# A change to a kernel

A Trainium2 kernel in raw Bass. Each change is traced through the code before it is run; then its result is given, and at the end why.

## The inputs

The reference program's inputs, by name, type and shape:

~~~text
L0_attn_x: float32 [8, 512, 128]
L0_attn_Wq: float32 [128, 128]
L0_attn_Wk: float32 [128, 128]
L0_attn_Wv: float32 [128, 128]
L0_ffn_gate_w: float32 [32, 128]
L0_ffn_e_bias: float32 [32]
L0_ffn_up_w: float32 [32, 64, 128]
L0_ffn_down_w: float32 [32, 128, 64]
L0_ffn_shared_up_w: float32 [256, 128]
L0_ffn_shared_down_w: float32 [128, 256]
~~~

## The kernel

This version passes the check below. Parts that the changes do not touch are left out, as marked.

~~~python
from contextlib import ExitStack
import concourse.bass as bass
import numpy as np
from concourse import mybir
F32 = mybir.dt.float32
F32R = mybir.dt.float32r
BF16 = mybir.dt.bfloat16
ALU = mybir.AluOpType
ACT = mybir.ActivationFunctionType
AXX, AXXYZ = mybir.AxisListType.X, mybir.AxisListType.XYZ
P = 128
B, T, D = 8, 512, 128
TT = T // P
NT = B * TT
H, HD = 16, 8
QUAD = 4
NQ = H // QUAD
NE, EI = 32, 64
SI = 256
NG, GE = 8, 4
TOPG, TOPK = 4, 6
ROUTED_SCALE = 2.5
SLICES = NE * EI // P
EPS = P // EI
NSH = SI // P
# ... lines 26 to 32 left out
COPIES = 4
ROWS = COPIES * HD
MAX_PARTS = 3
TILES = TT * QUAD
# ... lines 37 to 39 left out
STORES = 8
LOADS = 2
MAXES = MAX_PARTS
# ... lines 43 to 49 stand in the diff
SC_AT = {}
DOWN_AT = {u: [] for u in range(UNITS)}
def place_scores():
    at = TILES + FIRST_AHEAD
# ... lines 54 to 61 stand in the diff
            at += n
            left -= n
    assert at == TILES * STEPS
# ... lines 65 to 75 left out
def build(nc, x, wqT, wkT, wvT, gateT, e_bias, upT, down, shared_upT, shared_down, rope, ident_d,
          expert_rows, head_rows, out):
    ctx = ExitStack()
    with ctx:
        def sb(name, shape, dt=F32):
            return ctx.enter_context(nc.sbuf_tensor(name, shape, dt))
        def sem(name):
            return ctx.enter_context(nc.semaphore(name))
# ... lines 84 to 86 left out
        xnT = sb("xnT", [P, B * T])
        wq = sb("wq", [P, D]); wk = sb("wk", [P, D]); wv = sb("wv", [P, D])
        gate = sb("gate", [P, NE]); ebias = sb("ebias", [P, NE])
# ... lines 90 to 103 stand in the diff
        v_aug = sb("v_aug", [P, 2, TT, H, VW])
        probs = sb("probs", [P, 2, QUAD, T])
        relu = sb("relu", [P, RELUS, T])
        gated = sb("gated", [P, 2, T])
        g = sb("g", [P, 2, T])
        sh = sb("sh", [P, NSH, T])
# ... lines 110 to 120 left out
        sig = sb("sig", [P, NT, NE])
# ... lines 122 to 125 left out
        msk = sb("msk", [P, TT, NE + 2]); etop = sb("etop", [P, TT, 8]); emark = sb("emark", [P, TT, NE + 2])
        wsum = sb("wsum", [P, 2, TT]); junk = sb("junk", [P, 1])
        bank = [ctx.enter_context(nc.psum_tensor(n, [P, 512], F32))
# ... lines 129 to 147 stand in the diff
        n_step = sem("n_step"); n_cut = sem("n_cut"); m_turned = sem("m_turned"); m_ready = sem("m_ready")
        t_done = sem("t_done"); probs_ready = sem("probs_ready")
        pv_done = sem("pv_done"); att_ready = sem("att_ready"); att_turned = sem("att_turned")
        rec_ready = sem("rec_ready"); atty_ready = sem("atty_ready")
        v_done = sem("v_done"); v_ready = sem("v_ready")
        gate_turned = sem("gate_turned")
        up_done = sem("up_done"); relu_ready = sem("relu_ready")
        gated_ready = sem("gated_ready"); g_ready = sem("g_ready")
        sh_done = sem("sh_done"); sh_relu = sem("sh_relu"); sh_ready = sem("sh_ready")
        down_done = sem("down_done"); shdown_done = sem("shdown_done")
# ... lines 158 to 176 stand in the diff
        def rows_of(h):
            return slice(h * ROWS, (h + 1) * ROWS)
        def max_rows_of(h):
# ... lines 180 to 183 left out
        def x_of(i):
            return x_first[:, i * TT:(i + 1) * TT, :] if i < FIRST_X else x_next[:]
        def proj_b(i, w):
            return st_b[w] if i == 0 else (pv_b, acc_b)[w] if i == 1 else up_b
        def wait(eng, semaphore, count):
            if count > 0:
                eng.wait_ge(semaphore, count)
        def cut_max(own, eng, s):
            own.wait_ge(s_read, (s + 1) * TILES)
            wait(own, m_turned, s)
            src = nmax[:, s % 2, :]
            eng.tensor_copy(n_parts[:, 0, :], src).then_inc(n_step, 1)
            own.wait_ge(n_step, s * MAX_PARTS + 1)
            eng.tensor_tensor(n_rest[:], src, n_parts[:, 0, :], ALU.subtract).then_inc(n_step, 1)
            own.wait_ge(n_step, s * MAX_PARTS + 2)
            eng.tensor_copy(n_parts[:, 1, :], n_rest[:]).then_inc(n_step, 1)
            own.wait_ge(n_step, s * MAX_PARTS + 3)
            eng.tensor_tensor(n_parts[:, 2, :], n_rest[:], n_parts[:, 1, :], ALU.subtract).then_inc(n_cut, 1)
        block = ctx.enter_context(nc.Block())
        @block.sync
        def _(sp):
            def load_x(i):
                if i > FIRST_X:
                    sp.wait_ge(xn_ready, i - 1)
                sp.dma_start(x_of(i), x[i * T:(i + 1) * T, :].rearrange("(t p) d -> p t d", p=P)).then_inc(x_ld[i], 16)
            def store_rows(b, w, heads, done):
                dram, copies = ((q_dram, Q_COPIES), (k_dram, K_COPIES))[w]
                t_at = slice(b * T, (b + 1) * T)
                for part, ready in ((0, hi_ready), (1, lo_ready)):
                    sp.wait_ge(ready, b * 2 + w + 1)
                    for c in copies[part]:
                        sp.dma_start(dram[heads, c, :, t_at],
                                     qk_parts[heads.start * HD:heads.stop * HD, w, part, :].bitcast(F32)).then_inc(done, 16)
            def store_parts(b):
                for w in range(2):
                    store_rows(b, w, slice(0, H), stored)
            def load_stack(b, j):
# ... lines 221 to 228 stand in the diff
                    sp.dma_start(stacks[:, j, w, :].bitcast(F32),
                                 dram[j * QUAD:(j + 1) * QUAD, :, :, t_at].rearrange("h c d t -> (h c d) t")
                                 ).then_inc(st_ld[j], 16)
            def load_max(s):
                sp.wait_ge(m_ready, s + 1)
                wait(sp, t_done, (s - 1) * TILES)
                for k in range(MAX_PARTS):
                    sp.dma_start(m_rows[k::ROWS, s % 2, :].rearrange("h (q t) -> h q t", t=P),
                                 m_parts[k * TILES:(k + 1) * TILES, :]).then_inc(m_ld[s % NQ], 16)
            def store_gates(b):
                sp.wait_ge(gT_ready, b + 1)
                sp.dma_start(gate_dram[b * NE:(b + 1) * NE, :], gT[:]).then_inc(gate_stored, 16)
            def load_gates(group):
                b, j = group // NQ, group % NQ
# ... lines 243 to 249 stand in the diff
                    sp.dma_start(gate_at[e * EI:(e + 1) * EI, group % RING, :, :],
                                 gate_dram[b * NE:(b + 1) * NE, :].rearrange("(j n e) t -> j e n t", n=GATES, e=EPS)[j, e]
                                 .partition_broadcast(EI)).then_inc(gate_ld[group % RING], 16)
            def load_residual(b):
                wait(sp, sum_ready, b)
                sp.dma_start(x_res[:], x[b * T:(b + 1) * T, :].rearrange("(t p) d -> p t d", p=P)
                             ).then_inc(x_res_ld, 16)
            def store_y(b):
                sp.wait_ge(y_ready, b + 1)
                sp.dma_start(out[b * T:(b + 1) * T, :].rearrange("(t p) d -> p t d", p=P),
# ... lines 260 to 284 stand in the diff
            for s in range(STEPS):
                b, j = s // NQ, s % NQ
                if s + 1 < STEPS:
# ... lines 288 to 302 left out
                if b + 1 < B:
                    sp.wait_ge(t_done, (s + 1) * TILES)
                    load_stack(b + 1, j)
            store_y(B - 1)
            sp.wait_ge(y_stored, B * 16)
        @block.gpsimd
        def _(pool):
            def set_v(i):
# ... lines 311 to 320 stand in the diff
                v, inv, p0, t0 = (ln[:, k, at] for k in range(4))
                step = [first]
                def then(ins):
                    step[0] += 1
                    ins.then_inc(ln_step, 1)
                    pool.wait_ge(ln_step, step[0])
                pool.wait_ge(var_ready, batches[-1] + 1)
                then(nc.gpsimd.tensor_scalar(v, mv[:, at, 1], 1.0, EPS_LN, ALU.mult, ALU.add))
                then(nc.gpsimd.tensor_tensor(p0, v, half[:, 0:n], ALU.pow))
                then(nc.gpsimd.tensor_tensor(t0, p0, p0, ALU.mult))
                then(nc.gpsimd.tensor_tensor(inv, t0, v, ALU.mult))
                then(nc.gpsimd.tensor_scalar(t0, inv, -0.5, 1.5, ALU.mult, ALU.add))
                then(nc.gpsimd.tensor_tensor(inv, p0, t0, ALU.mult))
            def normalise(i, tiles):
                if i < FIRST_X:
                    pool.wait_ge(x_ld[i], 16)
                if tiles[0] == 0:
                    wait(pool, xnT_psum, i - 1)
                for k in tiles:
                    t = i * TT + k
                    last = nc.gpsimd.tensor_scalar(xn[:, i % 2, k, :], x_of(i)[:, k, :], mv[:, t, 0:1], ln[:, 1, t:t + 1],
                                                   ALU.subtract, ALU.mult)
                    if k == TT - 1:
# ... lines 344 to 354 stand in the diff
                    nc.gpsimd.tensor_copy(qk_parts[:, w, 0, :], src).then_inc(hi_ready, 1)
                else:
                    pool.wait_ge(hi_ready, b * 2 + w + 1)
                    nc.gpsimd.tensor_tensor(qk_parts[:, w, 1, :], src, qk_parts[:, w, 0, :].bitcast(F32),
                                            ALU.subtract).then_inc(lo_ready, 1)
# ... lines 360 to 373 left out
            def finish(b):
                pool.wait_ge(sum_ready, b + 1)
                pool.wait_ge(atty_ready, (b + 1) * NQ)
                wait(pool, y_stored, b * 16)
                nc.gpsimd.tensor_tensor(y[:, 1, :], y[:, 0, :], att_y[:].rearrange("p t j c -> p (t j c)"),
                                        ALU.add).then_inc(y_ready, 1)
# ... lines 380 to 400 stand in the diff
                if kt == CUT_KT - 1 and NQ < q + 1 < STEPS:
                    cut_max(pool, nc.gpsimd, q + 1)
# ... lines 403 to 405 left out
                    split(b + 2, SPLIT_UNIT.index(n))
                if n in SQUARE_UNIT and b + 1 < B:
# ... lines 408 to 414 stand in the diff
            finish(B - 1)
# ... lines 416 to 432 stand in the diff
                if b < 2:
                    act.wait_ge(v_set, 2 * b + 2)
                wait(act, pv_done, (b - 1) * SLICES)
                nc.scalar.activation(v_aug[:, b % 2, :, :, 0:HD],
                                     up_b[:].rearrange("p (t h d) -> p t h d", t=TT, h=H), ACT.Copy).then_inc(v_ready, 1)
# ... lines 438 to 444 stand in the diff
                    act.wait_ge(m_ld[(s - 1) % NQ], ((s - 1) // NQ + 1) * (MAXES * 16))
                nc.scalar.activation(m_parts[:], up_b[0:MAX_PARTS * TILES, 0:P], ACT.Copy).then_inc(m_ready, 1)
            def gate_out(b):
                act.wait_ge(gate_turned, b + 1)
                wait(act, gate_stored, b * 16)
                nc.scalar.activation(gT[:, :], up_b[0:NE, :], ACT.Copy).then_inc(gT_ready, 1)
# ... lines 451 to 455 left out
            def relu_out(u):
                act.wait_ge(up_done, u + 1)
                wait(act, g_ready, u - RELUS + 1)
                nc.scalar.activation(relu[:, u % RELUS, :], up_b[:], ACT.Relu).then_inc(relu_ready, 1)
            def att_evac(q):
                act.wait_ge(pv_done, (q + 1) * TT)
                wait(act, att_turned, q)
# ... lines 463 to 484 stand in the diff
                    relu_out(u - 1)
                exponent(u, 0)
# ... lines 487 to 495 left out
                if b + 1 < B:
                    if n == V_UNIT and b:
                        v_out(b + 1)
                    if n in SH_UNIT:
                        shared_relu(b + 1, SH_UNIT.index(n))
# ... lines 501 to 509 stand in the diff
                    if n == LOGIT_UNIT:
                        logits_out(b + 2)
# ... lines 512 to 516 left out
        def _(dve):
            done = [0]
            def then(ins):
                done[0] += 1
                ins.then_inc(link, 1)
                dve.wait_ge(link, done[0])
            def stats_of(i):
                dve.wait_ge(x_ld[i], 16)
                at = i * TT if i < FIRST_X else 0
                for t in range(TT):
                    last = nc.vector.bn_stats(stats[:, at + t, :], x_of(i)[:, t, :])
                then(last)
            def moments(i):
                at = i * TT if i < FIRST_X else 0
                for t in range(TT):
                    last = nc.vector.bn_aggr(mv[:, i * TT + t, :], stats[:, at + t, :])
                return last
            def invert_first():
# ... lines 535 to 538 left out
                then(nc.vector.tensor_tensor(l4[2], l4[3], l4[1], ALU.add))
                then(nc.vector.tensor_scalar(l4[3], l4[2], 0.5, None, ALU.mult))
# ... lines 541 to 571 stand in the diff
                if piece == 0:
# ... lines 573 to 579 stand in the diff
                    nc.vector.tensor_tensor(pr(1), e4[:, :, :, 0], e4[:, :, :, 1], ALU.min)
                    nc.vector.tensor_tensor(pr(2), e4[:, :, :, 2], e4[:, :, :, 3], ALU.max)
# ... lines 582 to 588 left out
                elif piece == 2:
                    for t in range(TT):
                        last = nc.vector.max(out=gtop[:, t, :], in_=gsc[:, t, 0:NG])
                    then(last)
                    then(nc.vector.memset(gtop[:, :, TOPG:], LOW))
                elif piece == 3:
                    for t in range(TT):
                        last = nc.vector.match_replace(out=gmark[:, t, :], in_to_replace=gtop[:, t, :],
# ... lines 597 to 603 left out
                elif piece == 5:
                    for t in range(TT):
                        last = nc.vector.max(out=etop[:, t, :], in_=msk[:, t, 0:NE])
                    then(last)
                    then(nc.vector.memset(etop[:, :, TOPK:], LOW))
                elif piece == 6:
                    for t in range(TT):
                        last = nc.vector.match_replace(out=emark[:, t, :], in_to_replace=etop[:, t, :],
# ... lines 612 to 618 left out
                elif piece == 8:
                    then(nc.vector.reciprocal(wsum[:, 0, :], wsum[:, 1, :]))
                    then(nc.vector.tensor_scalar(wsum[:, 1, :], wsum[:, 0, :], ROUTED_SCALE, None, ALU.mult))
                    wait(dve, gate_turned, b)
# ... lines 623 to 629 stand in the diff
                if i == 0:
                    wait(dve, n_cut, s - 1)
                at = max_column(i)
                nc.vector.tensor_reduce(out=nmax[:, s % 2, at:at + 1], in_=sc_b[tile % SC_BANKS][:],
                                        op=ALU.max, axis=AXX, negate=True).then_inc(s_read, 1)
            def att_out(q):
# ... lines 636 to 642 left out
                nc.vector.tensor_tensor(att_y[:, :, j, :].rearrange("p t (h d) -> p t h d", d=HD),
                                        a4[:, :, 0:HD].rearrange("p (t h) d -> p t h d", h=QUAD),
                                        rec[:].rearrange("p (t h) -> p t h", h=QUAD).unsqueeze(3)
                                        .to_broadcast([P, TT, QUAD, HD]), ALU.mult).then_inc(atty_ready, 1)
            def add_residual(b):
                dve.wait_ge(x_res_ld, (b + 1) * 16)
                dve.wait_ge(down_done, (b + 1) * SLICES)
# ... lines 650 to 677 stand in the diff
                if n == SUM_UNIT and b:
                    add_residual(b - 1)
# ... lines 680 to 687 left out
                if b + FIRST_X < B:
                    if n == STATS_UNIT:
                        stats_of(b + FIRST_X)
                    if n == AGGR_UNIT:
# ... lines 692 to 698 stand in the diff
                if n in end and b + 1 < B:
                    route(b + 1, end[n])
            att_out(STEPS - 1)
            add_residual(B - 1)
# ... lines 703 to 726 stand in the diff
                    m = nc.tensor.matmul(up_b[:, t * NE:(t + 1) * NE], xnT[:, i * T + t * P:i * T + (t + 1) * P], gate[:],
                                         start=True, stop=True)
# ... lines 729 to 734 left out
            def shared_up(b, i):
                nc.tensor.matmul(up_b[:], sup[:, i * P:(i + 1) * P], xnT[:, b * T:(b + 1) * T],
                                 start=True, stop=True).then_inc(sh_done, 1)
# ... lines 738 to 742 left out
            def max_transpose(s):
# ... lines 744 to 746 left out
                nc.tensor.matmul(up_b[0:MAX_PARTS * TILES, 0:P], n_parts[:].rearrange("p k c -> p (k c)"),
                                 ident_b[:], start=True, stop=True).then_inc(m_turned, 1)
            def att_transpose(q):
                pe.wait_ge(att_ready, q + 1)
                for t in range(TT):
                    m = nc.tensor.transpose(up_b[:, t * P:(t + 1) * P], att_sb[:, t * P:(t + 1) * P], ident[:])
                m.then_inc(att_turned, 1)
# ... lines 754 to 764 stand in the diff
            def weights_max(u, h):
                j, kt = u // TT % NQ, u % TT
                if kt == 0 and h == 0:
# ... lines 768 to 775 stand in the diff
            def weights_product(u, h):
                j, kt = u // TT % NQ, u % TT
                nc.tensor.matmul(st_b[h % 2][:], stacks[rows_of(h), j, 1, kt * P:(kt + 1) * P],
                                 stacks[rows_of(h), j, 0, :], start=False, stop=True).then_inc(t_done, 1)
# ... lines 780 to 786 left out
            def pv(u):
                b, j, kt = u // SLICES, u // TT % NQ, u % TT
# ... lines 789 to 810 left out
            def shared_down(b, i):
                pe.wait_ge(sh_ready, b * NSH + i + 1)
                down_slice(sh[:, i, :], sdn[:, i, :], False, False).then_inc(shdown_done, 1)
            def expert_up(u):
                b, n, kt, q = u // SLICES, u % SLICES, u % TT, u // TT
# ... lines 816 to 824 left out
                if b + 1 < B:
                    if n == V_UNIT and b:
                        pe.wait_ge(v_ready, b + 2)
                    if n in SH_UNIT:
                        pe.wait_ge(sh_relu, (b + 1) * NSH + SH_UNIT.index(n) + 1)
# ... lines 830 to 888 stand in the diff
                if u:
                    pv(u - 1)
                wait(pe, relu_ready, u)
# ... lines 892 to 899 left out
                if b + 1 < B:
                    if n == V_UNIT and b:
                        make_v(b + 1)
                    if n in SH_UNIT:
                        shared_up(b + 1, SH_UNIT.index(n))
# ... lines 905 to 913 stand in the diff
                    if n == LOGIT_UNIT:
# ... lines 915 to 923 stand in the diff
                    for i in range(NSH):
                        shared_down(0, i)
# ... lines 926 to 933 left out
def kernel(L0_attn_x, L0_attn_Wq, L0_attn_Wk, L0_attn_Wv, L0_ffn_gate_w, L0_ffn_e_bias, L0_ffn_up_w,
# ... lines 935 to 942 left out
    rope = np.tile(np.stack([turn / np.sqrt(HD), turn], axis=1).reshape(2 * B, HD).T, (H, 1)).astype(np.float32)
# ... lines 944 to 969 left out
~~~

## The check

Each version is built for the chip and then run in the instruction-level simulator with its race detector on. The run must end, and the outputs must be finite and agree with the reference within bounds. A version can fail by a data race, a semaphore race, a deadlock, NaN or inf, wrong values, a read of memory that it has not written, or a refusal by the build. The simulator fills memory that was never written with NaN and refuses most reads of bytes that still belong to an earlier tile. The race detector takes semaphore waits and drains, with what follows from them, as order. Queue order serves between TensorE's matmuls and transposes, except in the row-tile case below; on another engine it does not order a compute instruction's write after an earlier compute instruction's read, whatever the distance. It also counts as data races, when nothing orders them, two engines on one PSUM bank and 32-partition quadrant, reads included; two matmuls from different row tiles of one tiling mode into one bank and quadrant; and two Pool instructions in which different Q7 cores both read or both write the same 16 partitions, the cores being counted from each operand's start partition. A wait on an engine's compute instruction covers its earlier compute instructions. Most reads of SBUF or PSUM bytes last written under another tensor's name are refused, padding included.

## Change 1, to the kernel above

~~~diff
--- before.py
+++ after.py
@@ -43,7 +43,7 @@
 LAG, FIRST_LAG = 2, 6
 SC_BANKS = 3
 AHEAD = 12
-FIRST_AHEAD = 4
+FIRST_AHEAD = 6
 FIRST_X = 3
 LN_STEPS = 6
 SC_HEAD = (2, 3, 0, 1)
@@ -54,8 +54,8 @@
     for u in range(UNITS):
         due = min(TILES * (u // TT + 1) + AHEAD + (u % TT + 1) * QUAD, TILES * STEPS)
         left = max(0, due - at)
-        if u < TT:
-            left = min(left, QUAD + 2)
+        if u < 2 * TT:
+            left = min(left, QUAD + 1)
         for couple in range(2):
             n = -(-left // (2 - couple))
             SC_AT[u, couple] = list(range(at, at + n))
@@ -90,14 +90,15 @@
         up = sb("up", [P, NE * EI]); dn = sb("dn", [P, SLICES, D])
         sup = sb("sup", [P, SI]); sdn = sb("sdn", [P, NSH, D])
         fac = sb("fac", [P, 2 * B])
-        w_rows = sb("w_rows", [P, 2, P]); low_fac = sb("low_fac", [P, 2]); low_row = sb("low_row", [P, 2])
-        ident = sb("ident", [P, P])
+        w_rows = sb("w_rows", [P, 2, 2, P]); low_fac = sb("low_fac", [P, 2]); low_row = sb("low_row", [P, 2])
+        sign_fac = sb("sign_fac", [P, 2]); low_part = sb("low_part", [P, 2, T])
+        ident = sb("ident", [P, P]); blank = sb("blank", [P, P]); blank_out = sb("blank_out", [P, 1])
         gate_at = sb("gate_at", [P, RING, GATES, T])
         x_first = gate_at[:].rearrange("p r g t -> p (r g t)").rearrange("p (n d) -> p n d", d=D)
         x_next = sb("x_next", [P, TT, D]); xn = sb("xn", [P, 2, TT, D])
         stats = sb("stats", [P, TT * FIRST_X, 6]); mv = sb("mv", [P, NT, 2])
         ln = sb("ln", [P, 4, NT]); half = sb("half", [P, NT])
-        qk32 = sb("qk32", [P, 2, B * T])
+        qk32 = sb("qk32", [P, 2, 2, T])
         stacks = sb("stacks", [P, NQ, 2, T], F32R)
         qk_parts = sb("qk_parts", [P, 2, 2, T], F32R)
         x_res = sb("x_res", [P, TT, D])
@@ -129,19 +130,22 @@
                 for n in ("sc0", "sc1", "sc2", "st0", "st1", "pv", "upb", "acc")]
         sc_b, st_b, pv_b, up_b, acc_b = bank[0:SC_BANKS], bank[3:5], bank[5], bank[6], bank[7]
         x_ld = [sem(f"x_ld{i}") for i in range(B)]
-        id_ld = sem("id_ld"); w_ld = sem("w_ld"); w2_ld = sem("w2_ld"); x_res_ld = sem("x_res_ld")
+        id_ld = sem("id_ld"); w_ld = sem("w_ld"); w2_ld = sem("w2_ld")
+        up_ld = sem("up_ld"); dn_ld = sem("dn_ld"); x_res_ld = sem("x_res_ld")
         st_ld = [sem(f"st_ld{j}") for j in range(NQ)]
         m_ld = [sem(f"m_ld{j}") for j in range(NQ)]
         gate_ld = [sem(f"gate_ld{i}") for i in range(RING)]
-        stored_1 = sem("stored_1"); stored_2 = sem("stored_2"); stored = sem("stored")
+        stored_2 = sem("stored_2"); stored = sem("stored")
         gate_stored = sem("gate_stored"); y_stored = sem("y_stored")
         ones_ready = sem("ones_ready"); half_ready = sem("half_ready"); v_set = sem("v_set")
         ident_ready = sem("ident_ready"); rows_ready = sem("rows_ready"); low_ready = sem("low_ready")
+        blank_ready = sem("blank_ready"); sigmoid_set = sem("sigmoid_set"); exp_set = sem("exp_set")
         link = sem("link"); var_ready = sem("var_ready"); std_ready = sem("std_ready"); ln_step = sem("ln_step")
         xn_first = sem("xn_first"); xn_ready = sem("xn_ready"); xnT_psum = sem("xnT_psum"); xnT_ready = sem("xnT_ready")
+        xnT_half = sem("xnT_half")
         logit_psum = sem("logit_psum"); exp_ready = sem("exp_ready"); sig_ready = sem("sig_ready")
         route_step = sem("route_step"); gates_ready = sem("gates_ready"); gT_ready = sem("gT_ready")
-        rows_psum = sem("rows_psum"); stack_low = sem("stack_low"); stack_set = sem("stack_set")
+        rows_psum = sem("rows_psum"); rows_high = sem("rows_high"); stack_set = sem("stack_set"); stack_1 = sem("stack_1")
         proj_ready = sem("proj_ready"); qk32_ready = sem("qk32_ready")
         hi_ready = sem("hi_ready"); lo_ready = sem("lo_ready")
         s_done = sem("s_done"); s_read = sem("s_read")
@@ -158,19 +162,20 @@
         sum_ready = sem("sum_ready"); y_ready = sem("y_ready")
         ATT_KT, MAX_KT, CUT_KT = 1, 2, 1
         X_UNIT, V_UNIT, Q_UNIT, K_UNIT, SH_UNIT, GATE_UNIT, LOGIT_UNIT = 0, 3, 4, 8, (7, 11), 12, 15
-        V1_UNIT, GATE0_UNIT = 1, 3
+        V1_UNIT, GATE0_UNIT, X2_UNIT, Q2_UNIT = 0, 4, 1, 3
         SHDOWN_UNIT = (4, 6)
         SQUARE_UNIT, SPLIT_UNIT = (7, 15), (5, 6, 9, 10)
         SUM_UNIT, Y_UNIT = 2, 3
         STATS_UNIT, AGGR_UNIT, LN_UNIT, NORM_UNIT = 10, 11, 11, (12, 13, 14, 14)
         ROUTE_MID, ROUTE_END = {3: 2, 4: 3, 7: 5, 8: 6}, {0: 0, 2: 1, 6: 4, 8: 7, 10: 8}
         ROUTE1_MID, ROUTE1_END = {6: 2, 7: 3, 8: 5, 10: 6}, {4: 0, 5: 1, 7: 4, 10: 7, 11: 8}
-        ROUTE0_FIRST, ROUTE0_MID, ROUTE0_END = 4, {1: 5, 2: 7}, {0: 4, 1: 6, 2: 8}
-        ROUTE_AT = (0, 3, 6, 8, 9, 12, 14, 15, 19, 21)
-        ROUTE_PIECES, ROUTE_STEPS = len(ROUTE_AT) - 1, ROUTE_AT[-1]
-        WARM_FIRST, WARM_COPY, WARM_CHAIN = 30, 6, 10
-        BESIDE = (("v", 0), ("shared", 0), ("shared", 1), ("x", 1), ("q", 1), ("k", 1), ("logits", 1))
-        NW1, NW2, NUP, NALL = 4, 3, 5, 7
+        ROUTE0_MID, ROUTE0_END = {0: 2, 1: 4, 2: 6, 3: 8}, {0: 3, 1: 5, 2: 7}
+        SIGMOIDS = 2
+        WARM_FIRST, WARM_COPY, WARM_CUT, WARM_AHEAD = 15, 3, 2, 3
+        BESIDE = (("q", 0), ("k", 0), ("rows", 1), ("rows", 0), ("v", 0), ("shared", 0), ("shared", 1), ("x", 1), ("q", 1))
+        BEHIND = {1: ("k", 1), 2: ("logits", 1)}
+        NW1, NW2, NUP, NDN = 4, 3, 2, 2
+        XN_HALF = T // 2
         Q_COPIES, K_COPIES = ((0, 1), (2, 3)), ((0, 2), (1, 3))
         def head_at(i):
             return SC_HEAD[i % QUAD], i // QUAD
@@ -221,8 +226,6 @@
                 t_at = slice(b * T, (b + 1) * T)
                 if b:
                     sp.wait_ge(stored, b * (STORES * 16))
-                elif j == 1:
-                    sp.wait_ge(stored_1, STORES * 16)
                 else:
                     sp.wait_ge(stored_2, STORES * 16)
                 for w, dram in ((0, q_dram), (1, k_dram)):
@@ -243,7 +246,7 @@
                 if j == 0:
                     sp.wait_ge(gate_stored, (b + 1) * 16)
                 if group == 0:
-                    sp.wait_ge(xn_first, 1)
+                    sp.wait_ge(xn_first, TT)
                     sp.wait_ge(xn_ready, FIRST_X - 1)
                 wait(sp, g_ready, (group - RING + 1) * GATES)
                 for e in range(EPS):
@@ -260,25 +263,22 @@
                              y[:, 1, :].rearrange("p (t d) -> p t d", d=D)).then_inc(y_stored, 16)
             load_x(0)
             sp.dma_start(ident[:], ident_d).then_inc(id_ld, 16)
-            for dst, src in ((wq, wqT), (wk, wkT), (fac, rope), (gate, gateT)):
+            for dst, src in ((wk, wkT), (wq, wqT), (fac, rope), (gate, gateT)):
                 sp.dma_start(dst[:], src).then_inc(w_ld, 16)
             load_x(1)
+            load_x(2)
             for dst, src in ((wv, wvT), (sup, shared_upT)):
                 sp.dma_start(dst[:], src).then_inc(w2_ld, 16)
             sp.dma_start(ebias[:], e_bias.partition_broadcast(P)).then_inc(w2_ld, 16)
-            load_x(2)
             for half_at in (slice(0, NE * EI // 2), slice(NE * EI // 2, NE * EI)):
-                sp.dma_start(up[:, half_at], upT[:, half_at]).then_inc(w2_ld, 16)
-            store_rows(0, 0, slice(QUAD, 2 * QUAD), stored_1)
-            store_rows(0, 1, slice(QUAD, 2 * QUAD), stored_1)
-            store_rows(0, 0, slice(2 * QUAD, H), stored_2)
-            load_stack(0, 1)
-            store_rows(0, 1, slice(2 * QUAD, H), stored_2)
+                sp.dma_start(up[:, half_at], upT[:, half_at]).then_inc(up_ld, 16)
+            for w in range(2):
+                store_rows(0, w, slice(2 * QUAD, H), stored_2)
             load_max(0)
             load_stack(0, 2)
             load_stack(0, 3)
-            sp.dma_start(sdn[:], shared_down.rearrange("(n p) d -> p n d", p=P)).then_inc(w2_ld, 16)
-            sp.dma_start(dn[:], down.rearrange("(n p) d -> p n d", p=P)).then_inc(w2_ld, 16)
+            sp.dma_start(sdn[:], shared_down.rearrange("(n p) d -> p n d", p=P)).then_inc(dn_ld, 16)
+            sp.dma_start(dn[:], down.rearrange("(n p) d -> p n d", p=P)).then_inc(dn_ld, 16)
             store_parts(1)
             load_x(FIRST_X)
             load_residual(0)
@@ -311,10 +311,15 @@
                 nc.gpsimd.memset(v_aug[:, i], 0.0).then_inc(v_set, 1)
                 pool.wait_ge(v_set, 2 * i + 1)
                 nc.gpsimd.memset(v_aug[:, i, :, :, HD:HD + 1], 1.0).then_inc(v_set, 1)
-            def replicate(w):
-                nc.gpsimd.tensor_copy(w_rows[:, w, :].rearrange("p (h c d) -> p h c d", c=COPIES, d=HD),
-                                      (wq, wk)[w][:, 0:QUAD * HD].rearrange("p (h d) -> p h d", d=HD).unsqueeze(2)
+            def replicate(j, w):
+                nc.gpsimd.tensor_copy(w_rows[:, j, w, :].rearrange("p (h c d) -> p h c d", c=COPIES, d=HD),
+                                      (wq, wk)[w][:, j * QUAD * HD:(j + 1) * QUAD * HD]
+                                      .rearrange("p (h d) -> p h d", d=HD).unsqueeze(2)
                                       .to_broadcast([P, QUAD, COPIES, HD])).then_inc(rows_ready, 1)
+            def second_stack(w):
+                pool.wait_ge(rows_high, 4 if w else 6)
+                rows = stacks[:, 1, w, :]
+                nc.gpsimd.tensor_tensor(rows, low_part[:, w, :], rows.bitcast(F32), ALU.add).then_inc(stack_1, 1)
             def inverse_std(batches, first):
                 at = slice(batches[0] * TT, (batches[-1] + 1) * TT)
                 n = at.stop - at.start
@@ -344,11 +349,10 @@
                         last.then_inc(xn_ready, 1)
             def split(b, k):
                 w, part = k // 2, k % 2
-                src = qk32[:, w, b * T:(b + 1) * T]
+                src = qk32[:, w, b % 2, :]
                 if part == 0:
                     pool.wait_ge(qk32_ready, b * 2 + w + 1)
                     if b == 1:
-                        pool.wait_ge(stored_1, STORES * 16)
                         pool.wait_ge(stored_2, STORES * 16)
                     elif b:
                         pool.wait_ge(stored, (b - 1) * (STORES * 16))
@@ -380,21 +384,25 @@
             nc.gpsimd.memset(ones[:], 1.0).then_inc(ones_ready, 1)
             nc.gpsimd.memset(half[:], -0.5).then_inc(half_ready, 1)
             pool.wait_ge(w_ld, NW1 * 16)
-            replicate(0)
-            replicate(1)
-            pool.wait_ge(xn_first, 1)
+            for j in range(2):
+                for w in (1, 0):
+                    replicate(j, w)
             set_v(0)
             pool.wait_ge(half_ready, 1)
-            inverse_std((1, 2), 0)
+            inverse_std((1,), 0)
+            normalise(1, range(TT))
             for k in range(4):
                 split(0, k)
-            normalise(1, range(TT))
+            second_stack(1)
+            second_stack(0)
             for i in range(NSH):
                 square(0, i)
+            set_v(1)
+            inverse_std((2,), LN_STEPS)
             normalise(2, range(TT))
-            set_v(1)
             for k in range(4):
                 split(1, k)
+            cut_max(pool, nc.gpsimd, 1)
             for u in range(UNITS):
                 b, n, kt, q = u // SLICES, u % SLICES, u % TT, u // TT
                 gating(u)
@@ -408,7 +416,7 @@
                     square(b + 1, SQUARE_UNIT.index(n))
                 if b + FIRST_X < B:
                     if n == LN_UNIT:
-                        inverse_std((b + FIRST_X,), (b + 1) * LN_STEPS)
+                        inverse_std((b + FIRST_X,), (b + FIRST_X - 1) * LN_STEPS)
                     tiles = [k for k in range(TT) if NORM_UNIT[k] == n]
                     if tiles:
                         normalise(b + FIRST_X, tiles)
@@ -416,17 +424,30 @@
         @block.scalar
         def _(act):
             def turned_out(i):
+                n = XN_HALF if i == 0 else T
                 act.wait_ge(xnT_psum, i + 1)
-                nc.scalar.activation(xnT[:, i * T:(i + 1) * T], up_b[:], ACT.Copy).then_inc(xnT_ready, 1)
+                nc.scalar.activation(xnT[:, i * T:i * T + n], up_b[:, 0:n], ACT.Copy).then_inc(xnT_ready, 1)
+            def stack_high(j, w):
+                act.wait_ge(rows_psum, 2 * j + 2 - w)
+                act.wait_ge(low_ready, 1)
+                src = (pv_b, acc_b)[w]
+                nc.scalar.activation(stacks[:, j, w, :], src[:], ACT.Copy, scale=sign_fac[:, w:w + 1]).then_inc(rows_high, 1)
+                if j:
+                    nc.scalar.activation(low_part[:, w, :], src[:], ACT.Copy, scale=low_fac[:, w:w + 1]
+                                         ).then_inc(rows_high, 1)
             def rotate(i, w):
                 act.wait_ge(proj_ready, i * 2 + w + 1)
-                nc.scalar.activation(qk32[:, w, i * T:(i + 1) * T], proj_b(i, w)[:], ACT.Copy,
+                wait(act, lo_ready, (i - 2) * 2 + w + 1)
+                nc.scalar.activation(qk32[:, w, i % 2, :], proj_b(i, w)[:], ACT.Copy,
                                      scale=fac[:, i * 2 + w:i * 2 + w + 1]).then_inc(qk32_ready, 1)
             def logits_out(i):
                 act.wait_ge(logit_psum, i + 1)
                 tiles = sig[:, i * TT:(i + 1) * TT, :].rearrange("p t e -> p (t e)")
+                if i < SIGMOIDS:
+                    nc.scalar.activation(tiles, up_b[:, 0:TT * NE], ACT.Sigmoid).then_inc(sig_ready, 1)
+                    return
                 nc.scalar.activation(tiles, up_b[:, 0:TT * NE], ACT.Exp, scale=-1.0).then_inc(exp_ready, 1)
-                act.wait_ge(exp_ready, i + 1)
+                act.wait_ge(exp_ready, i - SIGMOIDS + 1)
                 nc.scalar.activation(tiles, tiles, ACT.Copy, bias=1.0).then_inc(sig_ready, 1)
             def v_out(b):
                 act.wait_ge(v_done, b + 1)
@@ -438,7 +459,8 @@
             def shared_relu(b, i):
                 act.wait_ge(sh_done, b * NSH + i + 1)
                 wait(act, shdown_done, (b - 1) * NSH + i + 1)
-                nc.scalar.activation(sh[:, i, :], up_b[:], ACT.Relu).then_inc(sh_relu, 1)
+                src = up_b if b else st_b[i]
+                nc.scalar.activation(sh[:, i, :], src[:], ACT.Relu).then_inc(sh_relu, 1)
             def max_rows(s):
                 act.wait_ge(m_turned, s + 1)
                 if s:
@@ -463,22 +485,29 @@
                 nc.scalar.activation(att_sb[:], pv_b[:], ACT.Copy).then_inc(att_ready, 1)
             act.wait_ge(var_ready, 1)
             nc.scalar.activation(ln[:, 1, 0:TT], ln[:, 0, 0:TT], ACT.Sqrt).then_inc(std_ready, 1)
+            act.wait_ge(blank_ready, 1)
+            nc.scalar.activation(blank_out[:], blank[:, 0:1], ACT.Sigmoid).then_inc(sigmoid_set, 1)
             turned_out(0)
-            rotate(0, 0)
-            rotate(0, 1)
+            stack_high(0, 1)
+            stack_high(0, 0)
             logits_out(0)
-            for kind, i in BESIDE:
+            for kind, i in BESIDE + (("max", 0),) + tuple(BEHIND.values()):
                 if kind == "v":
                     v_out(i)
                 elif kind == "shared":
                     shared_relu(0, i)
                 elif kind == "x":
                     turned_out(i)
+                elif kind == "rows":
+                    stack_high(1, i)
                 elif kind in ("q", "k"):
                     rotate(i, "qk".index(kind))
                 elif kind == "logits":
                     logits_out(i)
-            max_rows(0)
+                elif kind == "max":
+                    max_rows(0)
+            act.wait_ge(sigmoid_set, 1)
+            nc.scalar.activation(blank_out[:], blank[:, 0:1], ACT.Exp).then_inc(exp_set, 1)
             for u in range(UNITS):
                 b, n, kt, q = u // SLICES, u % SLICES, u % TT, u // TT
                 if u:
@@ -501,9 +530,9 @@
                     if n == GATE_UNIT:
                         gate_out(b + 1)
                 if b + 2 < B:
-                    if n == X_UNIT:
+                    if n == (X_UNIT if b else X2_UNIT):
                         turned_out(b + 2)
-                    if n == Q_UNIT:
+                    if n == (Q_UNIT if b else Q2_UNIT):
                         rotate(b + 2, 0)
                     if n == K_UNIT:
                         rotate(b + 2, 1)
@@ -541,31 +570,33 @@
                 then(nc.vector.reciprocal(l4[1], l4[3]))
             def normalise_first():
                 for t in range(TT):
-                    last = nc.vector.tensor_scalar(xn[:, 0, t, :], x_of(0)[:, t, :], mv[:, t, 0:1], ln[:, 1, t:t + 1],
-                                                   ALU.subtract, ALU.mult)
-                last.then_inc(xn_first, 1)
+                    nc.vector.tensor_scalar(xn[:, 0, t, :], x_of(0)[:, t, :], mv[:, t, 0:1], ln[:, 1, t:t + 1],
+                                            ALU.subtract, ALU.mult).then_inc(xn_first, 1)
             def low_rows():
                 by_copy = ident[:].rearrange("p (h c d) -> p h c d", c=COPIES, d=HD)
                 nc.vector.tensor_reduce(out=low_row[:, 0:1], in_=by_copy[:, :, 2:4, :], op=ALU.add, axis=AXXYZ)
-                then(nc.vector.tensor_reduce(out=low_row[:, 1:2], in_=by_copy[:, :, 1::2, :], op=ALU.add, axis=AXXYZ))
+                return nc.vector.tensor_reduce(out=low_row[:, 1:2], in_=by_copy[:, :, 1::2, :], op=ALU.add, axis=AXXYZ)
+            def low_factors():
                 dve.wait_ge(w_ld, NW1 * 16)
-                nc.vector.tensor_tensor(low_fac[:], low_row[:], fac[:, 0:2], ALU.mult).then_inc(low_ready, 1)
-            def first_stack(w):
-                dve.wait_ge(rows_psum, w + 1)
-                dve.wait_ge(low_ready, 1)
-                src, rows = (pv_b, acc_b)[w], stacks[:, 0, w, :]
-                nc.vector.tensor_scalar(rows, src[:], low_fac[:, w:w + 1], None, ALU.mult).then_inc(stack_low, 1)
-                dve.wait_ge(stack_low, w + 1)
-                nc.vector.scalar_tensor_tensor(rows, src[:], fac[:, w:w + 1], rows.bitcast(F32), ALU.mult, ALU.subtract
+                then(nc.vector.tensor_tensor(low_fac[:], low_row[:], fac[:, 0:2], ALU.mult))
+                nc.vector.scalar_tensor_tensor(sign_fac[:], low_fac[:], -2.0, fac[:, 0:2], ALU.mult, ALU.add
+                                               ).then_inc(low_ready, 1)
+            def first_turned():
+                dve.wait_ge(xnT_psum, 1)
+                nc.vector.tensor_copy(xnT[:, XN_HALF:T], st_b[0][:, XN_HALF:T]).then_inc(xnT_half, 1)
+            def first_stack(w, columns):
+                dve.wait_ge(rows_high, 2 - w)
+                src, rows = (pv_b, acc_b)[w][:, columns], stacks[:, 0, w, columns]
+                nc.vector.scalar_tensor_tensor(rows, src, low_fac[:, w:w + 1], rows.bitcast(F32), ALU.mult, ALU.add
                                                ).then_inc(stack_set, 1)
             def apart(out_at, src, scalar, op):
                 return nc.vector.tensor_scalar(out_at, src, scalar, 0.0, op, ALU.max, accum_out=junk[:])
+            routed = [0]
             def route(b, piece):
-                count = [ROUTE_AT[piece]]
                 def then(ins):
-                    count[0] += 1
+                    routed[0] += 1
                     ins.then_inc(route_step, 1)
-                    dve.wait_ge(route_step, b * ROUTE_STEPS + count[0])
+                    dve.wait_ge(route_step, routed[0])
                 tiles = slice(b * TT, (b + 1) * TT)
                 e4 = sc[:].rearrange("p t (g e) -> p t g e", e=GE)
                 pr = lambda n: pair[:, n, :, :]
@@ -573,7 +604,8 @@
                     dve.wait_ge(sig_ready, b + 1)
                     if b == 0:
                         dve.wait_ge(w2_ld, NW2 * 16)
-                    then(nc.vector.reciprocal(sig[:, tiles, :], sig[:, tiles, :]))
+                    if b >= SIGMOIDS:
+                        then(nc.vector.reciprocal(sig[:, tiles, :], sig[:, tiles, :]))
                     then(nc.vector.tensor_tensor(sc[:], sig[:, tiles, :],
                                                  ebias[:, :].unsqueeze(1).to_broadcast([P, TT, NE]), ALU.add))
                     nc.vector.tensor_tensor(pr(0), e4[:, :, :, 0], e4[:, :, :, 1], ALU.max)
@@ -623,7 +655,6 @@
                     nc.vector.tensor_tensor(gates[:], tmp[:],
                                             wsum[:, 1, :].unsqueeze(2).to_broadcast([P, TT, NE]), ALU.mult
                                             ).then_inc(gates_ready, 1)
-                assert count[0] == ROUTE_AT[piece + 1]
             def row_max(tile):
                 s, i = tile // TILES, tile % TILES
                 dve.wait_ge(s_done, tile + 1)
@@ -650,28 +681,33 @@
                 wait(dve, y_ready, b)
                 nc.vector.tensor_tensor(y[:, 0, :], acc_b[:], x_res[:].rearrange("p t d -> p (t d)"),
                                         ALU.add).then_inc(sum_ready, 1)
+            nc.vector.memset(blank[:], 1.0).then_inc(blank_ready, 1)
             nc.vector.memset(gsc[:, :, NG:], LOW)
             nc.vector.memset(msk[:, :, NE:], LOW)
             stats_of(0)
             then(moments(0))
             nc.vector.tensor_scalar_add(ln[:, 0, 0:TT], mv[:, 0:TT, 1], EPS_LN).then_inc(var_ready, 1)
             dve.wait_ge(id_ld, 16)
-            low_rows()
+            then(low_rows())
             invert_first()
             normalise_first()
-            for i in (1, 2):
-                stats_of(i)
-                moments(i).then_inc(var_ready, 1)
-            nc.vector.tensor_copy(ident_b[:], ident[:]).then_inc(ident_ready, 1)
-            first_stack(0)
-            first_stack(1)
+            low_factors()
+            first_turned()
+            stats_of(1)
+            moments(1).then_inc(var_ready, 1)
+            first_stack(1, slice(0, T))
+            first_stack(0, slice(0, P))
+            first_stack(0, slice(P, T))
             for i in range(TILES):
                 row_max(i)
+            nc.vector.tensor_copy(ident_b[:], ident[:]).then_inc(ident_ready, 1)
             cut_max(dve, nc.vector, 0)
+            route(0, 0)
             for i in range(FIRST_AHEAD):
-                if i < ROUTE0_FIRST:
-                    route(0, i)
                 row_max(TILES + i)
+            stats_of(2)
+            moments(2).then_inc(var_ready, 1)
+            route(0, 1)
             for u in range(UNITS):
                 b, n, kt, q = u // SLICES, u % SLICES, u % TT, u // TT
                 mid, end = (ROUTE_MID, ROUTE_END) if b else (ROUTE1_MID, ROUTE1_END)
@@ -692,7 +728,7 @@
                         moments(b + FIRST_X).then_inc(var_ready, 1)
                 for tile in SC_AT[u, 1]:
                     row_max(tile)
-                if kt == CUT_KT and q + 1 <= NQ:
+                if kt == CUT_KT and 0 < q and q + 1 <= NQ:
                     cut_max(dve, nc.vector, q + 1)
                 if b == 0 and n in ROUTE0_END:
                     route(0, ROUTE0_END[n])
@@ -703,24 +739,27 @@
         @block.tensor
         def _(pe):
             def transpose_x(i):
-                if i == 0:
-                    pe.wait_ge(xn_first, 1)
-                else:
+                if i:
                     pe.wait_ge(xn_ready, i)
                 for t in range(TT):
-                    last = nc.tensor.transpose(up_b[:, t * P:(t + 1) * P], xn[:, i % 2, t, :], ident[:])
+                    if i == 0:
+                        pe.wait_ge(xn_first, t + 1)
+                    to = st_b[0] if i == 0 and t * P >= XN_HALF else up_b
+                    last = nc.tensor.transpose(to[:, t * P:(t + 1) * P], xn[:, i % 2, t, :], ident[:])
                 last.then_inc(xnT_psum, 1)
             def project(i, w):
                 pe.wait_ge(xnT_ready, i + 1)
                 nc.tensor.matmul(proj_b(i, w)[:], (wq, wk)[w][:], xnT[:, i * T:(i + 1) * T],
                                  start=True, stop=True).then_inc(proj_ready, 1)
-            def project_rows(w):
-                pe.wait_ge(rows_ready, w + 1)
-                nc.tensor.matmul((pv_b, acc_b)[w][:], w_rows[:, w, :], xnT[:, 0:T], start=True, stop=True
+            def project_rows(j, w):
+                pe.wait_ge(rows_ready, 2 * j + 2 - w)
+                if j:
+                    pe.wait_ge(stack_set, 1 if w else 3)
+                nc.tensor.matmul((pv_b, acc_b)[w][:], w_rows[:, j, w, :], xnT[:, 0:T], start=True, stop=True
                                  ).then_inc(rows_psum, 1)
             def warm(n, to):
                 for _ in range(n):
-                    nc.tensor.transpose(to[:, 0:P], ident[:], ident[:])
+                    nc.tensor.matmul(to[:, 0:P], blank[:], blank[:], start=True, stop=True)
             def logits(i):
                 pe.wait_ge(xnT_ready, i + 1)
                 for t in range(TT):
@@ -754,11 +793,14 @@
             def score(tile):
                 s, i = tile // TILES, tile % TILES
                 h, qt = head_at(i)
-                if i == 0:
-                    if s == 0:
-                        pe.wait_ge(stack_set, 2)
+                if s == 0:
+                    if i in (0, QUAD):
+                        pe.wait_ge(stack_set, 2 if i == 0 else 3)
+                elif i == 0:
+                    if s == 1:
+                        pe.wait_ge(stack_1, 2)
                     else:
-                        pe.wait_ge(st_ld[s % NQ], (s // NQ + (s % NQ > 0)) * (LOADS * 16))
+                        pe.wait_ge(st_ld[s % NQ], (s // NQ + (s % NQ > 1)) * (LOADS * 16))
                 wait(pe, s_read, tile - SC_BANKS + 1)
                 nc.tensor.matmul(sc_b[tile % SC_BANKS][:], stacks[rows_of(h), s % NQ, 0, qt * P:(qt + 1) * P],
                                  stacks[rows_of(h), s % NQ, 1, :], start=True, stop=True).then_inc(s_done, 1)
@@ -768,8 +810,6 @@
                     pe.wait_ge(m_ld[j], (u // SLICES + 1) * (MAXES * 16))
                 if u == 0 and h == 0:
                     pe.wait_ge(ones_ready, 1)
-                if u == 0 and h < 2:
-                    pe.wait_ge(qk32_ready, h + 1)
                 wait(pe, probs_ready, u * QUAD + h - 1)
                 nc.tensor.matmul(st_b[h % 2][:], ones[max_rows_of(h), :], m_rows[max_rows_of(h), u // TT % 2, :],
                                  start=True, stop=False)
@@ -830,59 +870,65 @@
                     if n == GATE_UNIT:
                         pe.wait_ge(gT_ready, b + 2)
                 if b + 2 < B:
-                    if n == X_UNIT:
+                    if n == (X_UNIT if b else X2_UNIT):
                         pe.wait_ge(xnT_ready, b + 3)
-                    if n == Q_UNIT:
+                    if n == (Q_UNIT if b else Q2_UNIT):
                         pe.wait_ge(qk32_ready, 2 * (b + 2) + 1)
                     if n == K_UNIT:
                         pe.wait_ge(qk32_ready, 2 * (b + 2) + 2)
                     if n == LOGIT_UNIT:
-                        pe.wait_ge(exp_ready, b + 3)
+                        pe.wait_ge(exp_ready, b + 3 - SIGMOIDS)
                 nc.tensor.matmul(up_b[:], up[:, n * P:(n + 1) * P], xnT[:, b * T:(b + 1) * T],
                                  start=True, stop=True).then_inc(up_done, 1)
             def beside(kind, i):
                 if kind == "v":
                     pe.wait_ge(w2_ld, NW2 * 16)
-                    pe.wait_ge(exp_ready, 1)
+                    pe.wait_ge(sig_ready, 1)
                     make_v(i)
                 elif kind == "shared":
-                    if i == 0:
-                        pe.wait_ge(v_ready, 1)
-                    else:
-                        pe.wait_ge(sh_relu, i)
-                    shared_up(0, i)
+                    pe.wait_ge(qk32_ready, i + 1)
+                    nc.tensor.matmul(st_b[i][:], sup[:, i * P:(i + 1) * P], xnT[:, 0:T],
+                                     start=True, stop=True).then_inc(sh_done, 1)
                 elif kind == "x":
-                    pe.wait_ge(sh_relu, NSH)
+                    pe.wait_ge(v_ready, 1)
                     transpose_x(i)
+                elif kind == "rows":
+                    project_rows(1, i)
                 elif kind in ("q", "k"):
-                    pe.wait_ge(stack_set, 2)
+                    if i:
+                        pe.wait_ge(rows_high, 6 if kind == "q" else 4)
                     project(i, "qk".index(kind))
                 elif kind == "logits":
+                    pe.wait_ge(m_ready, 1)
                     logits(i)
+            pe.wait_ge(blank_ready, 1)
+            warm(WARM_FIRST, sc_b[0])
             pe.wait_ge(id_ld, 16)
-            warm(WARM_FIRST, sc_b[0])
             transpose_x(0)
             warm(WARM_COPY, sc_b[0])
             pe.wait_ge(w_ld, NW1 * 16)
+            pe.wait_ge(xnT_half, 1)
             pe.wait_ge(xnT_ready, 1)
-            project_rows(0)
-            project_rows(1)
-            project(0, 0)
-            project(0, 1)
+            project_rows(0, 1)
+            project_rows(0, 0)
             logits(0)
             for i in range(TILES // 2):
                 score(2 * i)
                 score(2 * i + 1)
-                for kind, k in BESIDE[i:i + 1]:
-                    beside(kind, k)
-            pe.wait_ge(exp_ready, 2)
+                beside(*BESIDE[i])
+            beside(*BESIDE[TILES // 2])
+            pe.wait_ge(sh_relu, NSH)
+            warm(WARM_CUT, st_b[0])
+            pe.wait_ge(xnT_ready, 2)
             max_transpose(0)
-            pe.wait_ge(qk32_ready, 4)
-            warm(WARM_CHAIN, acc_b)
             for i in range(FIRST_AHEAD):
                 score(TILES + i)
-            warm(WARM_CHAIN, acc_b)
-            pe.wait_ge(m_ready, 1)
+                if i in BEHIND:
+                    beside(*BEHIND[i])
+                else:
+                    warm(WARM_AHEAD, st_b[0])
+            pe.wait_ge(sig_ready, 2)
+            pe.wait_ge(qk32_ready, 4)
             for u in range(UNITS):
                 b, n, kt, q = u // SLICES, u % SLICES, u % TT, u // TT
                 couple(u, 0)
@@ -905,9 +951,9 @@
                     if n == GATE_UNIT:
                         gate_transpose(b + 1)
                 if b + 2 < B:
-                    if n == X_UNIT:
+                    if n == (X_UNIT if b else X2_UNIT):
                         transpose_x(b + 2)
-                    if n == Q_UNIT:
+                    if n == (Q_UNIT if b else Q2_UNIT):
                         project(b + 2, 0)
                     if n == K_UNIT:
                         project(b + 2, 1)
@@ -915,9 +961,9 @@
                         logits(b + 2)
                 couple(u, 1)
                 if u == 0:
-                    pe.wait_ge(w2_ld, NUP * 16)
+                    pe.wait_ge(up_ld, NUP * 16)
                 if u == FIRST_LAG:
-                    pe.wait_ge(w2_ld, NALL * 16)
+                    pe.wait_ge(dn_ld, NDN * 16)
                 for e in DOWN_AT[u]:
                     expert_down(e)
                 if u == FIRST_LAG:
~~~

### Trace

1. The hunks in order:
- FIRST_AHEAD becomes 6, and the cap is QUAD+1 for eight units.
- `w_rows` gains a stack index. `sign_fac`, `low_part`, `blank` and `blank_out` are new. `qk32` becomes a two-batch ring.
- Semaphores: `stored_1` and `stack_low` go; `up_ld`, `dn_ld`, `blank_ready`, `sigmoid_set`, `exp_set`, `xnT_half`, `rows_high` and `stack_1` come.
- Unit tables, BESIDE and BEHIND change.
- SP: load order changes, and batch 0 stores only heads 8..15.
- Pool: `replicate` for two stacks, `second_stack`, split LN calls, and `cut_max(1)` before the loop.
- ACT: `stack_high`, Sigmoid for batches 0 and 1, the `qk32` ring wait, and shared relu from `st_b`.
- DVE: `first_turned`, three-part `first_stack`, later `stats_of(2)`, cumulative `routed`.
- PE: split first transpose, row projections for j=0 and 1, `warm` on `blank`, and new waits.

2. Does the score placement still reach its cuts? `at` starts at 16+6=22. Unit 0 has due 32 and left 10, capped at 5: tiles 22..26. Unit 1 takes 27..31, unit 2 takes 32..36, unit 3 takes 37..41, unit 4 takes 42..46. Unit 5 has due 52 and takes 47..51. DVE's `cut_max(2)` at u=5 needs s_read 48, and tile 47 has been read by then. Unit 8 reaches due 64, before the cut at u=9. At the end due is clamped to TILES*STEPS.

3. Is first-stack arithmetic still right? `sign_fac = low_fac*-2 + fac` is +fac on high rows and -fac on low rows. ACT writes round(sign_fac*src). DVE then adds low_fac*src: high rows add 0, and low rows become fac*src minus its rounded value. The second stack does the same sum with `low_part`, which ACT wrote. `low_fac` is ordered by `then`, and `low_ready` on the following instruction covers both factors for ACT.

4. Are the counts of `rows_psum` and `rows_high` right? PE projects (0,1), (0,0), (1,1), (1,0). `2*j+2-w` gives 1, 2, 3, 4, and the `replicate` order gives the same for `rows_ready`. `rows_high` is 1, 2 for j=0, then 3, 4 (w=1) and 5, 6 (w=0). `first_stack` waits 1 and 2; `second_stack` waits 4 and 6. All agree.

5. Do banks `pv_b` and `acc_b` collide? ACT reads `acc_b` and raises rows_high to 1; only then does DVE read it, while ACT is on `pv_b`. DVE reads `pv_b` after 2. `project_rows(1,1)` overwrites `acc_b` after stack_set 1, and `(1,0)` overwrites `pv_b` after 3. Projection q1 into `pv_b` waits rows_high 6, and k1 into `acc_b` waits 4. The unit loop starts after `pe.wait_ge(qk32_ready, 4)`, which closes both banks.

6. Does a score read the stack too early? Tiles 0..3 have qt=0 and read q columns 0:128 and all of k; stack_set 2 means exactly those. Tile 4 waits 3. Tile 16 waits stack_1 2, which Pool posts twice. Tile 32 waits st_ld[2] at 32. Tile 80 (s=5) waits st_ld[1] at (1+0)*32, the first load of that slot.

7. Is `xnT` complete for its first readers? Transposes 0 and 1 go to `up_b`, 2 and 3 to `st_b[0]`. ACT copies columns 0:256, DVE 256:512, both after xnT_psum 1. PE waits `xnT_half` and `xnT_ready` before any projection, so `project(0,0)` may also overwrite `st_b[0]`.

8. The wait on qk32 in `weights_max` is removed; what now frees `st_b`? Shared i writes `st_b[i]` after qk32_ready i+1. `sh_relu` NSH is waited before `warm(WARM_CUT, st_b[0])`, and from there no engine reads these banks until exponents. The last `warm(WARM_AHEAD, st_b[0])` is a full-array matmul, followed by row-tiled `weights_max` in the same bank. The stated collision concerns different row tiles of one tiling mode; these are different modes, so queue order serves.

9. Follow `up_b`: `logits(0)` after xnT_ready 1, v0 after sig_ready 1, x1 after v_ready 1, max transpose after xnT_ready 2, `logits(1)` after m_ready 1, loop after sig_ready 2. ACT's order is BESIDE, max, k1, logits 1, which matches PE. The V1 and GATE0 waits in `expert_up` are in lines left out.

10. `qk32` ring: `rotate(2,0)` overwrites slot 0 after lo_ready 1, and `rotate(2,1)` after 2. The lo instruction is Pool's last read of that part, and a wait on it covers the hi copy. `rotate(3,0)` waits 3, supplied by the pre-loop `split(1,*)`.

11. Can Pool's `cut_max(1)` deadlock? It needs s_read 32, that is tile 31 in unit 1. PE needs from Pool by then, among others, v_set, xn_ready 2 (for `transpose_x(2)`), and stack_1, all posted earlier in Pool order. `inverse_std((2,))` needs var_ready 3, which DVE posts after tiles 16..21; those depend only on `second_stack`, also earlier. DVE's tile 32 waits n_cut 1, and tile 48 waits n_cut 2. n_step is 3 after cut 0, and Pool starts only after m_turned 1, so its counts 4..6 cannot meet DVE's waits. DVE's cut 2 waits m_turned 2, which follows Pool's n_cut.

12. Gates now turn at u=4, piece 8 at u=3. PE's `couple(4,0)` needs load_max(1) first. If SP stored gates before that load, there would be a cycle; lines 288 to 302 are left out, so this is not shown. RELUS is also unseen. Route order 0,1 | 2,3,4,5,6,7,8 is sequential, and batch 1 starts at unit 4.

13. SP counts: batch 0 stores 2 × 4 = 8 DMAs, equal to STORES. w_ld has 4, w2_ld 3, up_ld 2, dn_ld 2. `load_gates(0)` overwrites `x_first` after xn_first 4 and xn_ready 2; Pool's normalise(2) follows var_ready 3, so DVE's statistics reads are covered.

14. LN steps: batch 1 uses 1..6, batch 2 uses 7..12, batch 3 starts at `(0+3-1)*6` = 12. `exp_ready` for i=2 is 1, and PE waits 0+3-2 = 1. `sig` skips the reciprocal only for b<2, where ACT already gave a sigmoid. SBUF shrinks, as `qk32` falls from 32 KiB to 8 KiB per partition.

15. Weighing: no fault is found in the printed lines. The riskiest new access is the `acc_b`/`pv_b` reuse by `project_rows(1, w)`, closed by `pe.wait_ge(stack_set, 1 if w else 3)`. What stays open is the unseen SP order around the later gate unit and RELUS, a possible deadlock. The forecast is a pass.

Verdict before the run: it passes the check (chance of passing: 77 in 100).

### Result

The version passed the check. It also gave the right result on a Trainium2 chip.

## Why change 1 passed

A near version failed with a data race:

~~~text
PsumBankConflict: PSUM bank conflict (core 0): Activation READ(upb) and the earlier DVE READ(upb) both use PSUM bank 6, partitions 0-31, and nothing orders them: the earlier instruction is DVE instruction #26 and engine Activation is only synchronized with DVE instructions through #23.
Prior Instruction I-3770 : DVE TensorCopy wait:S[xnT_psum]>=1 out=[dt.float32@xnT_set+256:[[4096, 128], [1, 256]]] in=[dt.float32@upb_set+256:[[512, 128], [1, 256]]]  update:S[xnT_half]++1
[cut]
~~~

From that version to this one:

~~~diff
--- before.py
+++ after.py
@@ -584,5 +584,5 @@
             def first_turned():
                 dve.wait_ge(xnT_psum, 1)
-                nc.vector.tensor_copy(xnT[:, XN_HALF:T], up_b[:, XN_HALF:T]).then_inc(xnT_half, 1)
+                nc.vector.tensor_copy(xnT[:, XN_HALF:T], st_b[0][:, XN_HALF:T]).then_inc(xnT_half, 1)
             def first_stack(w, columns):
                 dve.wait_ge(rows_high, 2 - w)
@@ -745,5 +745,6 @@
                     if i == 0:
                         pe.wait_ge(xn_first, t + 1)
-                    last = nc.tensor.transpose(up_b[:, t * P:(t + 1) * P], xn[:, i % 2, t, :], ident[:])
+                    to = st_b[0] if i == 0 and t * P >= XN_HALF else up_b
+                    last = nc.tensor.transpose(to[:, t * P:(t + 1) * P], xn[:, i % 2, t, :], ident[:])
                 last.then_inc(xnT_psum, 1)
             def project(i, w):
~~~

The weak place is the first turned batch, which two engines copy out of PSUM at once. ACT's `turned_out(0)` and DVE's `first_turned` both wait only for xnT_psum 1, so nothing orders their reads.

The near version put all four transposes in `up_b`. ACT read columns 0:256 and DVE 256:512 of one bank. The message names DVE's `TensorCopy` from `upb_set+256` and an Activation read of `upb`, bank 6, with Activation synchronised only through DVE #23. The part shown does not print the Activation instruction; likely it is `turned_out(0)`. Disjoint columns do not help. The message and the PSUM page give the rule: two engines must not be in one bank and 32-partition quadrant together, reads included. That page measured ScalarE-read against VectorE-read on trn2 as an error with mostly wrong data. The near version on a chip: not run.

Here `to = st_b[0] if i == 0 and t * P >= XN_HALF else up_b` sends transposes 2 and 3 to bank `st0`, and DVE copies from `st_b[0][:, XN_HALF:T]`. The readers sit in different banks. PE writes `st_b[0]` again in `project(0, 0)` only after `pe.wait_ge(xnT_half, 1)`, and `up_b` in `logits(0)` only after `pe.wait_ge(xnT_ready, 1)`.

The trace in hindsight. Step 7 decided it: it gives the right banks and columns, but asks only whether `xnT` is complete and whether `st_b[0]` may be written again. It never says that two readers in one bank would collide, and step 15 calls a different access the riskiest.

Step 11 is false in "those depend only on second_stack": tiles 16..21 also stand behind `pe.wait_ge(xnT_ready, 2)`, hence Pool's `normalise(1, range(TT))`, and tiles 19..21 behind m_ready 1, in `logits(1)`. The Pool parts come earlier on Pool, so its conclusion stands.

Steps 9, 12 and 15 left open lines that are not printed; the pass settles the feared deadlock around the later gate unit and RELUS for this version.

To carry over. When a PSUM evacuation is split between ScalarE and VectorE on one shared wait, check that the halves lie in different banks or different 32-partition quadrants, since disjoint columns of one bank and quadrant still collide even when both engines only read. Then check that the next writer of each bank waits for that bank's own reader.
